# A change to a kernel

A Trainium2 kernel in raw Bass. Each change is traced through the code before it is run; then its result is given, and at the end why.

## The inputs

From the reference program:

~~~python
kernel_name = 'mk_vit_tower_d1_tok_img512_r4_8e197e'
~~~

The reference program's inputs, by name, type and shape:

~~~text
x: float32 [128, 3, 196, 196]
L0_tok_W: float32 [128, 588]
L0_tok_b: float32 [128]
L0_tok_token: float32 [1, 128]
L0_tok_pos: float32 [197, 128]
L0_attn_q_proj: float32 [8, 128, 16]
L0_attn_k_proj: float32 [8, 128, 16]
L0_attn_v_proj: float32 [8, 128, 16]
L0_attn_q_bias: float32 [8, 16]
L0_attn_k_bias: float32 [8, 16]
L0_attn_v_bias: float32 [8, 16]
L0_attn_out_w: float32 [128, 128]
L0_ffn_W1: float32 [128, 128]
L0_ffn_b1: float32 [128]
L0_ffn_W2: float32 [128, 128]
L0_ffn_b2: float32 [128]
~~~

## The kernel

This version passes the check below. Parts that the changes do not touch are left out, as marked.

~~~python
import concourse.bass as bass
from concourse import mybir
from contextlib import ExitStack
F32 = mybir.dt.float32
F32R = mybir.dt.float32r
ALU = mybir.AluOpType
ACT = mybir.ActivationFunctionType
AX = mybir.AxisListType
B, C, IMG, GRID, D, H, DK = 128, 3, 196, 14, 128, 8, 16
PATCH = IMG // GRID
NPATCH = GRID * GRID
SEQ = NPATCH + 1
W = SEQ + 1
PAIRS = B // 2
SHIFTS = 3
ROWS = C * PATCH
STEPS = -(-PATCH // SHIFTS)
XW = 2 * GRID * IMG
TILE = ((0, 100), (100, 98))
LAP = ((0, 100), (98, 100))
KEYS = (100, 97)
G = 2
Q4 = 4
EPS = 1e-5
def vit_kernel(nc, x, wtok, wq, wk, wv, wo, w1, w2, tril_mask, center, mean, ident, pos2, cls_tok, cls_pos,
               cols, vbias, b2, out):
    ctx = ExitStack()
    with ctx:
        def sb(name, shape, dt=F32):
            return ctx.enter_context(nc.sbuf_tensor(name, shape, dt))
        def sem(name):
            return ctx.enter_context(nc.semaphore(name))
        wtok_sb = sb("wtok_sb", [SHIFTS * ROWS, STEPS, D])
        wq_sb = sb("wq_sb", [D, G, 128])
        wk_sb = sb("wk_sb", [D, G, 128])
# ... lines 36 to 55 left out
        mask_lo, mask_hi, one_16 = cols_sb[:, 2:3], cols_sb[:, 3:4], cols_sb[:, 4:5]
# ... lines 57 to 66 left out
        xhat = [sb(f"xhat{i}", [D, 2 * W]) for i in range(2)]
        q_sub = sb("q_sub", [128, G, 2, W], F32R)
        q_hl = [sb(f"q_hl{p}", [128, 2, G, W], F32R) for p in range(2)]
        k_hi = [sb(f"k_hi{p}", [128, 2, G, W], F32R) for p in range(2)]
        k_raw = sb("k_raw", [128, G, 2, W])
# ... lines 72 to 74 left out
        row_max = [sb(f"row_max{m}", [100, 2, G, 128], F32R) for m in range(2)]
        probs = [sb(f"probs{m}", [100, 2, Q4, G * W]) for m in range(2)]
        o_sb = sb("o_sb", [128, G * W])
        inv = sb("inv", [100, 2, G, Q4])
        o_tok = sb("o_tok", [100, 2, D])
        attn = sb("attn", [D, 2, W])
        pool_tick = sb("pool_tick", [128, 2])
        h2 = sb("h2", [D, 2, W])
        gelu = sb("gelu", [D, 2, W])
        out_sb = [sb(f"out_sb{p}", [100, 2, 2, D]) for p in range(2)]
        bank = [ctx.enter_context(nc.psum_tensor(f"bank{n}", [128, 512], F32)) for n in range(8)]
        M = bank[0:4]
        SA, ST = bank[4:6], bank[6:8]
        const_in = sem("const_in")
        pixels_in = [sem(f"pixels_in{p}") for p in range(2)]
        shifts_in = [sem(f"shifts_in{p}") for p in range(2)]
        stored = [sem(f"stored{p}") for p in range(2)]
        setup = sem("setup")
        ticked = sem("ticked")
        tok_done, xc_done = sem("tok_done"), [sem(f"xc_done{i}") for i in range(2)]
        var_done, spread_done = [[sem(f"{s}{i}") for i in range(2)] for s in ("var_done", "spread_done")]
        q_done, k_done, v_done = sem("q_done"), sem("k_done"), sem("v_done")
        score_done = sem("score_done")
        score_t_done = sem("score_t_done")
        max_t_done, pv_done = sem("max_t_done"), sem("pv_done")
        turn_done, unturn_done = sem("turn_done"), sem("unturn_done")
        oproj_done, ffn1_done, ffn2_done = sem("oproj_done"), sem("ffn1_done"), sem("ffn2_done")
        h_ready, h_kept_ready = sem("h_ready"), sem("h_kept_ready")
        sq_ready, var_ready, rstd_ready, xhat_ready = [
            [sem(f"{s}{i}") for i in range(2)] for s in ("sq_ready", "var_ready", "rstd_ready", "xhat_ready")]
        q_hl_ready, k_raw_ready, v_ready = sem("q_hl_ready"), sem("k_raw_ready"), sem("v_ready")
        max_ready = sem("max_ready")
        q_max_ready, attn_ready = sem("q_max_ready"), sem("attn_ready")
        o_ready = sem("o_ready")
        inv_ready, o_tok_ready = sem("inv_ready"), sem("o_tok_ready")
        h2_ready, out_ready, gelu_ready = sem("h2_ready"), sem("out_ready"), sem("gelu_ready")
        q_sub_ready, k_hi_ready = sem("q_sub_ready"), sem("k_hi_ready")
        exp_ready = sem("exp_ready")
        k_lo_ready = sem("k_lo_ready")
        def upto(eng, s, count):
            if not isinstance(count, int) or count > 0:
                eng.wait_ge(s, count)
        def exists(n):
            return not isinstance(n, int) or 0 <= n < PAIRS
        def over_pairs(eng, body):
            for n in range(2):
                body(n, 0, n)
            loops = (PAIRS - 4) // 2
            with eng.Fori(0, loops) as k:
                body(2 * k + 2, k + 1, 0)
                body(2 * k + 3, k + 1, 1)
            for n in range(2 * loops + 2, PAIRS + 2):
                body(n, n // 2, n % 2)
# ... lines 128 to 130 left out
        CONSTS = 16 * (len(consts) + 2)
        SETUP = 13
# ... lines 133 to 148 left out
            def store(n, half, par):
                sp.wait_ge(out_ready, n + 1)
                tokens = out[bass.ds(2 * n, 2), :, :].rearrange("m t d -> t m d")
                for t0, rows, src in ((0, 100, out_sb[par][0:100, :, 0, :]),
                                      (100, 96, out_sb[par][0:96, :, 1, :]),
                                      (196, 1, out_sb[par][96:97, :, 1, :])):
                    sp.dma_start(tokens[t0:t0 + rows, :, :], src).then_inc(stored[par], 16)
# ... lines 156 to 171 left out
                sp.wait_ge(stored[p], 48 * PAIRS // 2)
        @block.gpsimd
        def _(pool):
            def carry_waits(tick):
                upto(pool, ticked, tick)
                nc.gpsimd.tensor_tensor(pool_tick[:, 1:2], pool_tick[:, 0:1], pool_tick[:, 0:1], ALU.add).then_inc(ticked, 1)
            def inverse_deviation(i, n):
                pool.wait_ge(var_ready[i], n + 1)
                nc.gpsimd.tensor_tensor(rstd[i][:, :], var[i][:, :], neg_half[:, :], ALU.pow).then_inc(rstd_ready[i], 1)
            def keep_h(n, par):
                pool.wait_ge(h_ready, n + 1)
                upto(pool, h2_ready, n)
                carry_waits(3 * n + 2)
                nc.gpsimd.tensor_copy(h_kept[:, :, :], h[par][:, :, :]).then_inc(h_kept_ready, 1)
            def low_part_of_k(n, par):
                for g in range(G):
                    pool.wait_ge(k_raw_ready, 2 * n + g + 1)
                    carry_waits(3 * n + g)
                    nc.gpsimd.tensor_scalar(k_lo[par][:, :, g, :], k_raw[:, g, :, :], mask_lo, one_16,
                                            ALU.mult, ALU.add).then_inc(k_lo_ready, 1)
            def pair(n, half, par):
                if exists(n + 1):
                    inverse_deviation(0, n + 1)
                if exists(n):
                    keep_h(n, par)
                if exists(n - 1):
                    inverse_deviation(1, n - 1)
                if exists(n + 1):
                    low_part_of_k(n + 1, 1 - par)
            pool.wait_ge(setup, SETUP)
            inverse_deviation(0, 0)
            low_part_of_k(0, 0)
            over_pairs(pool, pair)
        @block.scalar
        def _(act):
            def copy_and_square(i, n):
                act.wait_ge(xc_done[i], n + 1)
                upto(act, xhat_ready[i], n)
                nc.scalar.activation(xc[i][:, :], M[i][:, 0:2 * W], ACT.Copy)
                nc.scalar.activation(sq[i][:, :], M[i][:, 0:2 * W], ACT.Square).then_inc(sq_ready[i], 1)
            def variance(i, n):
                act.wait_ge(var_done[i], n + 1)
                nc.scalar.activation(var[i][:, :], M[i][0:100, 0:4], ACT.Identity, bias=eps_c[0:100, :])\
                    .then_inc(var_ready[i], 1)
            def q_high(n, g):
                act.wait_ge(q_done, 2 * n + g + 1)
                upto(act, q_hl_ready, 2 * n + g - 1)
                nc.scalar.activation(q_sub[:, g, :, :], M[2 + g][:, 0:2 * W], ACT.Identity,
                                     bias=qb_hi[:, g:g + 1], scale=mask_hi).then_inc(q_sub_ready, 1)
            def k_high(n, par, g):
                act.wait_ge(k_done, 2 * n + g + 1)
                nc.scalar.activation(k_hi[par][:, :, g, :], M[2 * g][:, 0:2 * W], ACT.Identity,
                                     bias=kb[g]).then_inc(k_hi_ready, 1)
            def exp(n, m, u):
                kt, j = divmod(u, Q4)
                act.wait_ge(score_t_done, 16 * n + 8 * m + u + 1)
                nc.scalar.activation(probs[m][0:KEYS[kt], kt, j, :], ST[u % 2][0:KEYS[kt], 0:G * W], ACT.Exp,
                                     scale=DK ** -0.5).then_inc(exp_ready, 1)
            def copy_o(n, m):
                act.wait_ge(pv_done, 2 * n + m + 1)
                upto(act, turn_done, 2 * n + m)
                nc.scalar.activation(o_sb[:, :], M[2][:, 0:G * W], ACT.Copy).then_inc(o_ready, 1)
            def keep_attn(n, m):
                act.wait_ge(unturn_done, 2 * n + m + 1)
                upto(act, oproj_done, n)
                nc.scalar.activation(attn[:, m, :], M[2][:, 0:W], ACT.Copy).then_inc(attn_ready, 1)
            def ffn_gelu(n):
                act.wait_ge(ffn1_done, n + 1)
                nc.scalar.activation(gelu[:, :, :], M[1][:, 0:2 * W], ACT.Gelu, bias=b1_c).then_inc(gelu_ready, 1)
            def pair(n, half, par):
                for s in range(8):
                    if exists(n - 1):
                        exp(n - 1, 1, s)
                    if s == 0 and exists(n - 1):
                        copy_o(n - 1, 0)
                    if s == 2 and exists(n - 1):
                        keep_attn(n - 1, 0)
                    if s == 3 and exists(n - 2):
                        ffn_gelu(n - 2)
                    if s == 7 and exists(n + 1):
                        copy_and_square(0, n + 1)
                for s in range(8, 16):
                    if exists(n):
                        exp(n, 0, s - 8)
                    if s == 8 and exists(n - 1):
                        copy_o(n - 1, 1)
                    if s == 9 and exists(n + 1):
                        variance(0, n + 1)
                    if s == 10 and exists(n - 1):
                        keep_attn(n - 1, 1)
                    if s == 12 and exists(n + 1):
                        q_high(n + 1, 0)
                    if s == 12 and exists(n - 1):
                        copy_and_square(1, n - 1)
                    if s == 13 and exists(n + 1):
                        q_high(n + 1, 1)
                    if s == 13 and exists(n - 1):
                        variance(1, n - 1)
                    if s == 14 and exists(n + 1):
                        k_high(n + 1, 1 - par, 0)
                        k_high(n + 1, 1 - par, 1)
            act.wait_ge(setup, SETUP)
            copy_and_square(0, 0)
            variance(0, 0)
# ... lines 276 to 281 left out
        def _(dve):
            def embed(n, par):
                dve.wait_ge(tok_done, n + 1)
                upto(dve, h_kept_ready, n - 1)
                nc.vector.tensor_tensor(h[par][:, :, 1:SEQ], M[0][:, 0:2 * NPATCH].rearrange("p (m t) -> p m t", m=2),
                                        pos_b[:, :, :], ALU.add).then_inc(h_ready, 1)
            def normalise(i, n):
                dve.wait_ge(spread_done[i], n + 1)
                nc.vector.tensor_tensor(xhat[i][:, :], xc[i][:, :], M[i][:, 0:2 * W], ALU.mult).then_inc(xhat_ready[i], 1)
            def q_split(n, par, g):
                dve.wait_ge(q_sub_ready, 2 * n + g + 1)
                upto(dve, q_max_ready, 2 * n - 2)
                nc.vector.scalar_tensor_tensor(
                    out=q_hl[par][:, :, g, :], in0=M[2 + g][:, 0:2 * W].rearrange("p (m t) -> p m t", m=2),
                    scalar=qb[g], in1=q_sub[:, g, :, :].bitcast(F32), op0=ALU.add, op1=ALU.subtract)\
                    .then_inc(q_hl_ready, 1)
            def k_split(n, par, g):
                dve.wait_ge(k_hi_ready, 2 * n + g + 1)
                upto(dve, k_lo_ready, 2 * n + g - 1)
                nc.vector.scalar_tensor_tensor(
                    out=k_raw[:, g, :, :], in0=M[2 * g][:, 0:2 * W].rearrange("p (m t) -> p m t", m=2),
                    scalar=kb[g], in1=k_hi[par][:, :, g, :].bitcast(F32), op0=ALU.add, op1=ALU.subtract)\
                    .then_inc(k_raw_ready, 1)
            def v_out(n, par):
                dve.wait_ge(v_done, n + 1)
                for kt, rows in enumerate((100, 98)):
                    last = nc.vector.tensor_tensor(
                        v[par][0:rows, :, kt, :, 0:DK],
                        M[3][0:rows, :].rearrange("p (m k h d) -> p m k h d", m=2, k=2, h=H)[:, :, kt, :, :],
                        vb_sb[0:rows, :].rearrange("p (m h d) -> p m h d", m=2, h=H), ALU.add)
                last.then_inc(v_ready, 1)
            def maximum(n, m, u):
                qt, j = divmod(u, Q4)
                rows = TILE[qt][1]
                dve.wait_ge(score_done, 16 * n + 8 * m + u + 1)
                if u == 0:
                    upto(dve, max_t_done, 2 * n + m - 1)
                nc.vector.reduce_max(row_max[m][0:rows, qt, :, 32 * j + DK:32 * j + DK + 1],
                                     SA[u % 2][0:rows, 0:G * W].rearrange("p (g t) -> p g t", g=G)[:, :, 0:SEQ],
                                     AX.X).then_inc(max_ready, 1)
            def add_max(n, par, m):
                dve.wait_ge(max_t_done, 2 * n + m + 1)
                nc.vector.scalar_tensor_tensor(
                    out=q_max[m][:, :], in0=q_hl[par][:, m, :, :].rearrange("p g t -> p (g t)").bitcast(F32),
                    scalar=mask_lo, in1=(M[3], M[0])[m][:, 0:G * W], op0=ALU.mult, op1=ALU.add)\
                    .then_inc(q_max_ready, 1)
            def divide(n, m):
                dve.wait_ge(turn_done, 2 * n + m + 1)
                turned = M[2][0:100, :].rearrange("p (t g j r) -> p t g j r", t=2, g=G, j=Q4)
                upto(dve, o_tok_ready, 2 * n + m)
                nc.vector.reciprocal(inv[:, :, :, :], turned[:, :, :, :, DK]).then_inc(inv_ready, 1)
                dve.wait_ge(inv_ready, 2 * n + m + 1)
                nc.vector.tensor_tensor(
                    o_tok[:, :, :].rearrange("p t (h d) -> p (t h) d", d=DK),
                    M[2][0:100, :].rearrange("p (a r) -> p a r", r=32)[:, :, 0:DK],
                    inv[:, :, :, :].rearrange("p t g j -> p (t g j)").unsqueeze(2).to_broadcast([100, 16, DK]),
                    ALU.mult).then_inc(o_tok_ready, 1)
            def residual(n):
                dve.wait_ge(oproj_done, n + 1)
                dve.wait_ge(h_kept_ready, n + 1)
                nc.vector.tensor_tensor(h2[:, :, :], M[1][:, 0:2 * W].rearrange("p (m t) -> p m t", m=2), h_kept[:, :, :],
                                        ALU.add).then_inc(h2_ready, 1)
            def output(n, half, par):
                dve.wait_ge(ffn2_done, n + 1)
                upto(dve, stored[par], 48 * half)
                for tt, rows in enumerate(KEYS):
                    last = nc.vector.tensor_tensor(
                        out_sb[par][0:rows, :, tt, :],
                        M[1][0:rows, :].rearrange("p (m t d) -> p m t d", m=2, t=2)[:, :, tt, :],
                        b2_sb[0:rows, 0:2 * D].rearrange("p (m d) -> p m d", m=2), ALU.add)
                last.then_inc(out_ready, 1)
            def pair(n, half, par):
                if exists(n - 1):
                    add_max(n - 1, 1 - par, 1)
                for s in range(8):
                    if exists(n):
                        maximum(n, 0, s)
                    if s == 1 and exists(n - 1):
                        divide(n - 1, 0)
                    if s == 5 and exists(n + 1):
                        embed(n + 1, 1 - par)
                    if s == 6 and exists(n - 2):
                        output(n - 2, half - 1, par)
                if exists(n):
                    add_max(n, par, 0)
                for s in range(8, 16):
                    if exists(n):
                        maximum(n, 1, s - 8)
                    if s == 9 and exists(n - 1):
                        divide(n - 1, 1)
                    if s == 11 and exists(n + 1):
                        normalise(0, n + 1)
                    if s == 11 and exists(n - 1):
                        residual(n - 1)
                    if s == 12 and exists(n + 1):
                        q_split(n + 1, 1 - par, 0)
                    if s == 13 and exists(n + 1):
                        q_split(n + 1, 1 - par, 1)
                    if s == 14 and exists(n + 1):
                        k_split(n + 1, 1 - par, 0)
                        k_split(n + 1, 1 - par, 1)
                    if s == 15 and exists(n + 1):
                        v_out(n + 1, 1 - par)
                    if s == 15 and exists(n - 1):
                        normalise(1, n - 1)
            nc.vector.memset(pool_tick[:, :], 0.0).then_inc(setup, 1)
            nc.vector.memset(neg_half[:, :], -0.5).then_inc(setup, 1)
            dve.wait_ge(const_in, CONSTS)
            nc.vector.tensor_tensor(w1_sb[:, :], w1_raw[:, :], tril_sb[:, :], ALU.mult).then_inc(setup, 1)
            nc.vector.tensor_tensor(w2_sb[:, :], w2_raw[:, :], tril_sb[:, :], ALU.mult).then_inc(setup, 1)
            nc.vector.tensor_scalar(neg_ident[:, :], ident_sb[:, 0:100], -1.0, None, ALU.mult).then_inc(setup, 1)
            nc.vector.tensor_scalar(pos_b[:, :, :], pos_raw[:, :, :], tok_b, None, ALU.add).then_inc(setup, 1)
            nc.vector.tensor_scalar(qb_hi[:, :], cols_sb[:, 5:7], mask_hi, None, ALU.mult).then_inc(setup, 1)
            for p in range(2):
                nc.vector.memset(h[p][:, :, W - 1:W], 0.0)
# ... lines 397 to 412 left out
        def _(pe):
            mm = nc.tensor.matmul
            def embed(n, half, par, t):
                rows = min(SHIFTS, PATCH - SHIFTS * t) * ROWS
                if t == 0:
                    pe.wait_ge(shifts_in[par], 32 * (half + 1))
                    if isinstance(n, int) and n == 1:
                        pe.wait_ge(k_raw_ready, 1)
                    else:
                        upto(pe, q_max_ready, 2 * n - 2)
                view = pixels[par][:, :].rearrange("p (r j q) -> p r j q", j=GRID, q=PATCH)
                last = mm(M[0][:, 0:2 * NPATCH], wtok_sb[0:rows, t, :], view[0:rows, :, :, SHIFTS * t],
                          start=t == 0, stop=t == STEPS - 1)
                if t == STEPS - 1:
                    last.then_inc(tok_done, 1)
            def centre(i, ready, tokens, n):
                pe.wait_ge(ready, n + 1)
                mm(M[i][:, 0:2 * W], center_sb[:, :], tokens[:, :, :], start=True, stop=True).then_inc(xc_done[i], 1)
            def variance(i, n):
                pe.wait_ge(sq_ready[i], n + 1)
                for m in range(2):
                    for tt, (t0, rows) in enumerate(LAP):
                        c = 2 * m + tt
                        last = mm(M[i][0:rows, c:c + 1], sq[i][:, m * W + t0:m * W + t0 + rows], mean_sb[:, 0:1],
                                  start=True, stop=True)
                last.then_inc(var_done[i], 1)
            def spread_deviation(i, n):
                pe.wait_ge(rstd_ready[i], n + 1)
                for m in range(2):
                    for tt, (t0, rows) in enumerate(LAP):
                        c = 2 * m + tt
                        last = mm(M[i][:, m * W + t0:m * W + t0 + rows], rstd[i][0:rows, c:c + 1].to_broadcast([rows, D]),
                                  ident_sb[0:rows, 0:rows], is_transpose=True, start=True, stop=True)
                last.then_inc(spread_done[i], 1)
            def project_q(n, g):
                pe.wait_ge(xhat_ready[0], n + 1)
                if g == 0:
                    upto(pe, attn_ready, 2 * n - 2)
                else:
                    upto(pe, q_max_ready, 2 * n - 1)
                mm(M[2 + g][:, 0:2 * W], wq_sb[:, g, :], xhat[0][:, :], start=True, stop=True).then_inc(q_done, 1)
            def project_k(n, g):
                if g == 1:
                    pe.wait_ge(q_hl_ready, 2 * n + 1)
                mm(M[2 * g][:, 0:2 * W], wk_sb[:, g, :], xhat[0][:, :], start=True, stop=True).then_inc(k_done, 1)
            def project_v(n):
                pe.wait_ge(q_hl_ready, 2 * n + 2)
                for m in range(2):
                    for kt, (t0, rows) in enumerate(TILE):
                        c = (2 * m + kt) * D
                        last = mm(M[3][0:rows, c:c + D], xhat[0][:, m * W + t0:m * W + t0 + rows], wv_sb[:, :],
                                  start=True, stop=True)
                last.then_inc(v_done, 1)
            def scores(n, par, m, u):
                unit = 16 * n + 8 * m + u
                qt, j = divmod(u, Q4)
                t0, rows = TILE[qt]
                r = slice(32 * j, 32 * j + 32)
                if m == 0 and u == 0:
                    pe.wait_ge(q_hl_ready, 2 * n + 2)
                    pe.wait_ge(k_hi_ready, 2 * n + 2)
                upto(pe, max_ready, unit - 1)
                for g in range(G):
                    last = mm(SA[u % 2][0:rows, g * W:(g + 1) * W], q_hl[par][r, m, g, t0:t0 + rows],
                              k_hi[par][r, m, g, :], start=True, stop=True)
                last.then_inc(score_done, 1)
            def transpose_max(n, m):
                pe.wait_ge(max_ready, 16 * n + 8 * m + 8)
                if m == 0:
                    pe.wait_ge(v_ready, n + 1)
                elif exists(n + 1):
                    pe.wait_ge(k_raw_ready, 2 * n + 3)
                for qt, (t0, rows) in enumerate(TILE):
                    for g in range(G):
                        last = mm((M[3], M[0])[m][:, g * W + t0:g * W + t0 + rows], row_max[m][0:rows, qt, g, :],
                                  neg_ident[0:rows, 0:rows], start=True, stop=True)
                last.then_inc(max_t_done, 1)
            def scores_t(n, par, m, u):
                unit = 16 * n + 8 * m + u
                kt, j = divmod(u, Q4)
                t0, rows = TILE[kt][0], KEYS[kt]
                r = slice(32 * j, 32 * j + 32)
                if u == 0:
                    pe.wait_ge(k_lo_ready, 2 * n + 2)
                    pe.wait_ge(q_max_ready, 2 * n + m + 1)
                upto(pe, exp_ready, unit - 1)
                for g in range(G):
                    c = slice(g * W, (g + 1) * W)
                    mm(ST[u % 2][0:rows, c], k_hi[par][r, m, g, t0:t0 + rows], q_hl[par][r, m, g, :],
                       start=True, stop=False)
                    last = mm(ST[u % 2][0:rows, c], k_lo[par][r, m, g, t0:t0 + rows], q_max[m][r, c],
                              start=False, stop=True)
                last.then_inc(score_t_done, 1)
            def weigh_v(n, par, m):
                pe.wait_ge(exp_ready, 16 * n + 8 * m + 8)
                if m == 1:
                    pe.wait_ge(attn_ready, 2 * n + 1)
                elif exists(n + 1):
                    pe.wait_ge(k_raw_ready, 2 * n + 4)
                for g in range(G):
                    for kt in range(2):
                        for j in range(Q4):
                            last = mm(M[2][32 * j:32 * j + 32, g * W:(g + 1) * W],
                                      v[par][0:KEYS[kt], m, kt, 4 * g + j, :],
                                      probs[m][0:KEYS[kt], kt, j, g * W:(g + 1) * W],
                                      start=kt == 0, stop=kt == 1)
                last.then_inc(pv_done, 1)
            def turn_output(n, m):
                pe.wait_ge(o_ready, 2 * n + m + 1)
                for g in range(G):
                    for tt, (t0, rows) in enumerate(LAP):
                        c = (G * tt + g) * 128
                        last = mm(M[2][0:rows, c:c + 128], o_sb[:, g * W + t0:g * W + t0 + rows], ident_sb[:, :],
                                  is_transpose=True, start=True, stop=True)
                last.then_inc(turn_done, 1)
            def turn_back(n, m):
                pe.wait_ge(o_tok_ready, 2 * n + m + 1)
                for tt, (t0, rows) in enumerate(LAP):
                    last = mm(M[2][:, t0:t0 + rows], o_tok[0:rows, tt, :], ident_sb[0:rows, 0:rows],
                              is_transpose=True, start=True, stop=True)
                last.then_inc(unturn_done, 1)
            def project_out(n):
                pe.wait_ge(attn_ready, 2 * n + 2)
                upto(pe, out_ready, n)
                last = mm(M[1][:, 0:2 * W], wo_sb[:, :], attn[:, :, :], start=True, stop=True)
                last.then_inc(oproj_done, 1)
            def ffn1(n):
                pe.wait_ge(xhat_ready[1], n + 1)
                mm(M[1][:, 0:2 * W], w1_sb[:, :], xhat[1][:, :], start=True, stop=True).then_inc(ffn1_done, 1)
            def ffn2(n, m):
                if m == 0:
                    pe.wait_ge(gelu_ready, n + 1)
                for tt, (t0, _) in enumerate(TILE):
                    rows = KEYS[tt]
                    dst = M[1][0:rows, (2 * m + tt) * D:(2 * m + tt + 1) * D]
                    mm(dst, h2[:, m, t0:t0 + rows], ident_sb[:, :], is_transpose=True, start=True, stop=False)
                    last = mm(dst, gelu[:, m, t0:t0 + rows], w2_sb[:, :], start=False, stop=True)
                if m == 1:
                    last.then_inc(ffn2_done, 1)
            def pair(n, half, par):
                half_next = half if par == 0 else half + 1
                if exists(n - 1):
                    transpose_max(n - 1, 1)
                for s in range(8):
                    if exists(n):
                        scores(n, par, 0, s)
                    if exists(n - 1):
                        scores_t(n - 1, 1 - par, 1, s)
                    if s == 0 and exists(n - 1):
                        weigh_v(n - 1, 1 - par, 0)
                    if s == 1 and exists(n - 1):
                        turn_output(n - 1, 0)
                    if s == 2 and exists(n - 1):
                        turn_back(n - 1, 0)
                    if 1 <= s <= STEPS and exists(n + 1):
                        embed(n + 1, half_next, 1 - par, s - 1)
                    if s == 3 and exists(n - 2):
                        ffn1(n - 2)
                    if s in (5, 6) and exists(n - 2):
                        ffn2(n - 2, s - 5)
                    if s == 7 and exists(n + 1):
                        centre(0, h_ready, h[1 - par], n + 1)
                if exists(n):
                    transpose_max(n, 0)
                for s in range(8, 16):
                    if exists(n):
                        scores(n, par, 1, s - 8)
                        scores_t(n, par, 0, s - 8)
                    if s == 8 and exists(n - 1):
                        weigh_v(n - 1, 1 - par, 1)
                    if s == 9 and exists(n - 1):
                        turn_output(n - 1, 1)
                    if s == 9 and exists(n + 1):
                        variance(0, n + 1)
                    if s == 10 and exists(n - 1):
                        turn_back(n - 1, 1)
                    if s == 11 and exists(n + 1):
                        spread_deviation(0, n + 1)
                    if s == 11 and exists(n - 1):
                        project_out(n - 1)
                    if s == 12 and exists(n + 1):
                        project_q(n + 1, 0)
                    if s == 12 and exists(n - 1):
                        centre(1, h2_ready, h2, n - 1)
                    if s == 13 and exists(n + 1):
                        project_q(n + 1, 1)
                    if s == 13 and exists(n - 1):
                        variance(1, n - 1)
                    if s == 14 and exists(n + 1):
                        project_k(n + 1, 0)
                        project_k(n + 1, 1)
                    if s == 15 and exists(n - 1):
                        spread_deviation(1, n - 1)
                    if s == 15 and exists(n + 1):
                        project_v(n + 1)
            pe.wait_ge(setup, SETUP)
            for t in range(STEPS):
                embed(0, 0, 0, t)
# ... lines 611 to 629 left out
    def twice(w):
        w = np.asarray(w).reshape(G, Q4, D, DK).transpose(2, 0, 1, 3)
        return c(np.stack([w, w], axis=3).reshape(D, G, 128))
    def twice_bias(b):
        b = np.asarray(b).reshape(G, Q4, DK)
        return np.stack([b, b], axis=2).reshape(G, 128).transpose(1, 0)
# ... lines 636 to 664 left out
def kernel(**inputs):
# ... lines 666 to 671 left out
    for name, a in _layout(inputs).items():
        a = _np.ascontiguousarray(a)
        arrays[f"in_{name}"] = a
        args[name] = nc.dram_tensor(f"in_{name}", a.shape, _mybir.dt.from_np(a.dtype), kind="ExternalInput").ap()
    out = nc.dram_tensor("out_0", (B, SEQ, D), F32, kind="ExternalOutput").ap()
# ... lines 677 to 680 left out
~~~

## The check

Each version is built for the chip and then run in the instruction-level simulator with its race detector on. The run must end, and the outputs must be finite and agree with the reference within bounds. A version can fail by a data race, a semaphore race, a deadlock, NaN or inf, wrong values, a read of memory that it has not written, or a refusal by the build. The simulator fills memory that was never written with NaN and refuses most reads of bytes that still belong to an earlier tile.

## Change 1, to the kernel above

~~~diff
--- before.py
+++ after.py
@@ -22,6 +22,7 @@
 G = 2
 Q4 = 4
 EPS = 1e-5
+LAG = 10
 def vit_kernel(nc, x, wtok, wq, wk, wv, wo, w1, w2, tril_mask, center, mean, ident, pos2, cls_tok, cls_pos,
                cols, vbias, b2, out):
     ctx = ExitStack()
@@ -85,6 +86,7 @@
         bank = [ctx.enter_context(nc.psum_tensor(f"bank{n}", [128, 512], F32)) for n in range(8)]
         M = bank[0:4]
         SA, ST = bank[4:6], bank[6:8]
+        Q_BANK, K_BANK = (M[1], M[3]), (M[0], M[1])
         const_in = sem("const_in")
         pixels_in = [sem(f"pixels_in{p}") for p in range(2)]
         shifts_in = [sem(f"shifts_in{p}") for p in range(2)]
@@ -114,6 +116,8 @@
         def upto(eng, s, count):
             if not isinstance(count, int) or count > 0:
                 eng.wait_ge(s, count)
+        def transposed_unit(n, s):
+            return (n - 1, *divmod(s + 16 - LAG, 8)) if s < LAG else (n, *divmod(s - LAG, 8))
         def exists(n):
             return not isinstance(n, int) or 0 <= n < PAIRS
         def over_pairs(eng, body):
@@ -190,13 +194,12 @@
                     nc.gpsimd.tensor_scalar(k_lo[par][:, :, g, :], k_raw[:, g, :, :], mask_lo, one_16,
                                             ALU.mult, ALU.add).then_inc(k_lo_ready, 1)
             def pair(n, half, par):
+                if exists(n - 1):
+                    keep_h(n - 1, 1 - par)
+                if exists(n - 2):
+                    inverse_deviation(1, n - 2)
                 if exists(n + 1):
                     inverse_deviation(0, n + 1)
-                if exists(n):
-                    keep_h(n, par)
-                if exists(n - 1):
-                    inverse_deviation(1, n - 1)
-                if exists(n + 1):
                     low_part_of_k(n + 1, 1 - par)
             pool.wait_ge(setup, SETUP)
             inverse_deviation(0, 0)
@@ -216,11 +219,11 @@
             def q_high(n, g):
                 act.wait_ge(q_done, 2 * n + g + 1)
                 upto(act, q_hl_ready, 2 * n + g - 1)
-                nc.scalar.activation(q_sub[:, g, :, :], M[2 + g][:, 0:2 * W], ACT.Identity,
+                nc.scalar.activation(q_sub[:, g, :, :], Q_BANK[g][:, 0:2 * W], ACT.Identity,
                                      bias=qb_hi[:, g:g + 1], scale=mask_hi).then_inc(q_sub_ready, 1)
             def k_high(n, par, g):
                 act.wait_ge(k_done, 2 * n + g + 1)
-                nc.scalar.activation(k_hi[par][:, :, g, :], M[2 * g][:, 0:2 * W], ACT.Identity,
+                nc.scalar.activation(k_hi[par][:, :, g, :], K_BANK[g][:, 0:2 * W], ACT.Identity,
                                      bias=kb[g]).then_inc(k_hi_ready, 1)
             def exp(n, m, u):
                 kt, j = divmod(u, Q4)
@@ -239,37 +242,31 @@
                 act.wait_ge(ffn1_done, n + 1)
                 nc.scalar.activation(gelu[:, :, :], M[1][:, 0:2 * W], ACT.Gelu, bias=b1_c).then_inc(gelu_ready, 1)
             def pair(n, half, par):
-                for s in range(8):
+                for s in range(16):
+                    p, m, u = transposed_unit(n, s)
+                    if exists(p):
+                        exp(p, m, u)
+                    if exists(n - 2):
+                        if s == 2:
+                            copy_and_square(1, n - 2)
+                        if s == 3:
+                            variance(1, n - 2)
+                        if s == 6:
+                            ffn_gelu(n - 2)
                     if exists(n - 1):
-                        exp(n - 1, 1, s)
-                    if s == 0 and exists(n - 1):
-                        copy_o(n - 1, 0)
-                    if s == 2 and exists(n - 1):
-                        keep_attn(n - 1, 0)
-                    if s == 3 and exists(n - 2):
-                        ffn_gelu(n - 2)
-                    if s == 7 and exists(n + 1):
-                        copy_and_square(0, n + 1)
-                for s in range(8, 16):
-                    if exists(n):
-                        exp(n, 0, s - 8)
-                    if s == 8 and exists(n - 1):
-                        copy_o(n - 1, 1)
-                    if s == 9 and exists(n + 1):
-                        variance(0, n + 1)
-                    if s == 10 and exists(n - 1):
-                        keep_attn(n - 1, 1)
-                    if s == 12 and exists(n + 1):
-                        q_high(n + 1, 0)
-                    if s == 12 and exists(n - 1):
-                        copy_and_square(1, n - 1)
-                    if s == 13 and exists(n + 1):
-                        q_high(n + 1, 1)
-                    if s == 13 and exists(n - 1):
-                        variance(1, n - 1)
-                    if s == 14 and exists(n + 1):
-                        k_high(n + 1, 1 - par, 0)
-                        k_high(n + 1, 1 - par, 1)
+                        if s in (5, 11):
+                            copy_o(n - 1, s // 8)
+                        if s in (7, 13):
+                            keep_attn(n - 1, s // 8)
+                    if exists(n + 1):
+                        if s == 7:
+                            copy_and_square(0, n + 1)
+                        if s == 8:
+                            variance(0, n + 1)
+                        if s in (11, 12):
+                            q_high(n + 1, s - 11)
+                        if s in (13, 14):
+                            k_high(n + 1, 1 - par, s - 13)
             act.wait_ge(setup, SETUP)
             copy_and_square(0, 0)
             variance(0, 0)
@@ -292,14 +289,14 @@
                 dve.wait_ge(q_sub_ready, 2 * n + g + 1)
                 upto(dve, q_max_ready, 2 * n - 2)
                 nc.vector.scalar_tensor_tensor(
-                    out=q_hl[par][:, :, g, :], in0=M[2 + g][:, 0:2 * W].rearrange("p (m t) -> p m t", m=2),
+                    out=q_hl[par][:, :, g, :], in0=Q_BANK[g][:, 0:2 * W].rearrange("p (m t) -> p m t", m=2),
                     scalar=qb[g], in1=q_sub[:, g, :, :].bitcast(F32), op0=ALU.add, op1=ALU.subtract)\
                     .then_inc(q_hl_ready, 1)
             def k_split(n, par, g):
                 dve.wait_ge(k_hi_ready, 2 * n + g + 1)
                 upto(dve, k_lo_ready, 2 * n + g - 1)
                 nc.vector.scalar_tensor_tensor(
-                    out=k_raw[:, g, :, :], in0=M[2 * g][:, 0:2 * W].rearrange("p (m t) -> p m t", m=2),
+                    out=k_raw[:, g, :, :], in0=K_BANK[g][:, 0:2 * W].rearrange("p (m t) -> p m t", m=2),
                     scalar=kb[g], in1=k_hi[par][:, :, g, :].bitcast(F32), op0=ALU.add, op1=ALU.subtract)\
                     .then_inc(k_raw_ready, 1)
             def v_out(n, par):
@@ -323,7 +320,7 @@
                 dve.wait_ge(max_t_done, 2 * n + m + 1)
                 nc.vector.scalar_tensor_tensor(
                     out=q_max[m][:, :], in0=q_hl[par][:, m, :, :].rearrange("p g t -> p (g t)").bitcast(F32),
-                    scalar=mask_lo, in1=(M[3], M[0])[m][:, 0:G * W], op0=ALU.mult, op1=ALU.add)\
+                    scalar=mask_lo, in1=M[3][:, 0:G * W], op0=ALU.mult, op1=ALU.add)\
                     .then_inc(q_max_ready, 1)
             def divide(n, m):
                 dve.wait_ge(turn_done, 2 * n + m + 1)
@@ -351,39 +348,34 @@
                         b2_sb[0:rows, 0:2 * D].rearrange("p (m d) -> p m d", m=2), ALU.add)
                 last.then_inc(out_ready, 1)
             def pair(n, half, par):
-                if exists(n - 1):
-                    add_max(n - 1, 1 - par, 1)
-                for s in range(8):
+                for s in range(16):
+                    if s == 1 and exists(n - 1):
+                        add_max(n - 1, 1 - par, 1)
+                    if s == 9 and exists(n):
+                        add_max(n, par, 0)
                     if exists(n):
-                        maximum(n, 0, s)
-                    if s == 1 and exists(n - 1):
-                        divide(n - 1, 0)
-                    if s == 5 and exists(n + 1):
-                        embed(n + 1, 1 - par)
-                    if s == 6 and exists(n - 2):
-                        output(n - 2, half - 1, par)
-                if exists(n):
-                    add_max(n, par, 0)
-                for s in range(8, 16):
-                    if exists(n):
-                        maximum(n, 1, s - 8)
-                    if s == 9 and exists(n - 1):
-                        divide(n - 1, 1)
-                    if s == 11 and exists(n + 1):
-                        normalise(0, n + 1)
-                    if s == 11 and exists(n - 1):
-                        residual(n - 1)
-                    if s == 12 and exists(n + 1):
-                        q_split(n + 1, 1 - par, 0)
-                    if s == 13 and exists(n + 1):
-                        q_split(n + 1, 1 - par, 1)
-                    if s == 14 and exists(n + 1):
-                        k_split(n + 1, 1 - par, 0)
-                        k_split(n + 1, 1 - par, 1)
-                    if s == 15 and exists(n + 1):
-                        v_out(n + 1, 1 - par)
-                    if s == 15 and exists(n - 1):
-                        normalise(1, n - 1)
+                        maximum(n, s // 8, s % 8)
+                    if exists(n - 2):
+                        if s == 0:
+                            residual(n - 2)
+                        if s == 5:
+                            normalise(1, n - 2)
+                        if s == 9:
+                            output(n - 2, half - 1, par)
+                    if exists(n - 1):
+                        if s in (6, 12):
+                            divide(n - 1, s // 8)
+                    if exists(n + 1):
+                        if s == 4:
+                            embed(n + 1, 1 - par)
+                        if s == 10:
+                            normalise(0, n + 1)
+                        if s in (11, 12):
+                            q_split(n + 1, 1 - par, s - 11)
+                        if s in (13, 14):
+                            k_split(n + 1, 1 - par, s - 13)
+                        if s == 15:
+                            v_out(n + 1, 1 - par)
             nc.vector.memset(pool_tick[:, :], 0.0).then_inc(setup, 1)
             nc.vector.memset(neg_half[:, :], -0.5).then_inc(setup, 1)
             dve.wait_ge(const_in, CONSTS)
@@ -416,10 +408,7 @@
                 rows = min(SHIFTS, PATCH - SHIFTS * t) * ROWS
                 if t == 0:
                     pe.wait_ge(shifts_in[par], 32 * (half + 1))
-                    if isinstance(n, int) and n == 1:
-                        pe.wait_ge(k_raw_ready, 1)
-                    else:
-                        upto(pe, q_max_ready, 2 * n - 2)
+                    upto(pe, k_raw_ready, 2 * n - 1)
                 view = pixels[par][:, :].rearrange("p (r j q) -> p r j q", j=GRID, q=PATCH)
                 last = mm(M[0][:, 0:2 * NPATCH], wtok_sb[0:rows, t, :], view[0:rows, :, :, SHIFTS * t],
                           start=t == 0, stop=t == STEPS - 1)
@@ -447,14 +436,14 @@
             def project_q(n, g):
                 pe.wait_ge(xhat_ready[0], n + 1)
                 if g == 0:
-                    upto(pe, attn_ready, 2 * n - 2)
+                    upto(pe, out_ready, n - 2)
                 else:
                     upto(pe, q_max_ready, 2 * n - 1)
-                mm(M[2 + g][:, 0:2 * W], wq_sb[:, g, :], xhat[0][:, :], start=True, stop=True).then_inc(q_done, 1)
+                mm(Q_BANK[g][:, 0:2 * W], wq_sb[:, g, :], xhat[0][:, :], start=True, stop=True).then_inc(q_done, 1)
             def project_k(n, g):
                 if g == 1:
                     pe.wait_ge(q_hl_ready, 2 * n + 1)
-                mm(M[2 * g][:, 0:2 * W], wk_sb[:, g, :], xhat[0][:, :], start=True, stop=True).then_inc(k_done, 1)
+                mm(K_BANK[g][:, 0:2 * W], wk_sb[:, g, :], xhat[0][:, :], start=True, stop=True).then_inc(k_done, 1)
             def project_v(n):
                 pe.wait_ge(q_hl_ready, 2 * n + 2)
                 for m in range(2):
@@ -481,10 +470,10 @@
                 if m == 0:
                     pe.wait_ge(v_ready, n + 1)
                 elif exists(n + 1):
-                    pe.wait_ge(k_raw_ready, 2 * n + 3)
+                    pe.wait_ge(v_ready, n + 2)
                 for qt, (t0, rows) in enumerate(TILE):
                     for g in range(G):
-                        last = mm((M[3], M[0])[m][:, g * W + t0:g * W + t0 + rows], row_max[m][0:rows, qt, g, :],
+                        last = mm(M[3][:, g * W + t0:g * W + t0 + rows], row_max[m][0:rows, qt, g, :],
                                   neg_ident[0:rows, 0:rows], start=True, stop=True)
                 last.then_inc(max_t_done, 1)
             def scores_t(n, par, m, u):
@@ -503,20 +492,18 @@
                     last = mm(ST[u % 2][0:rows, c], k_lo[par][r, m, g, t0:t0 + rows], q_max[m][r, c],
                               start=False, stop=True)
                 last.then_inc(score_t_done, 1)
-            def weigh_v(n, par, m):
-                pe.wait_ge(exp_ready, 16 * n + 8 * m + 8)
-                if m == 1:
-                    pe.wait_ge(attn_ready, 2 * n + 1)
-                elif exists(n + 1):
-                    pe.wait_ge(k_raw_ready, 2 * n + 4)
-                for g in range(G):
-                    for kt in range(2):
-                        for j in range(Q4):
-                            last = mm(M[2][32 * j:32 * j + 32, g * W:(g + 1) * W],
-                                      v[par][0:KEYS[kt], m, kt, 4 * g + j, :],
-                                      probs[m][0:KEYS[kt], kt, j, g * W:(g + 1) * W],
-                                      start=kt == 0, stop=kt == 1)
-                last.then_inc(pv_done, 1)
+            def weigh_v(n, par, m, g):
+                if g == 0:
+                    pe.wait_ge(exp_ready, 16 * n + 8 * m + 8)
+                    upto(pe, attn_ready, 2 * n + m)
+                for kt in range(2):
+                    for j in range(Q4):
+                        last = mm(M[2][32 * j:32 * j + 32, g * W:(g + 1) * W],
+                                  v[par][0:KEYS[kt], m, kt, 4 * g + j, :],
+                                  probs[m][0:KEYS[kt], kt, j, g * W:(g + 1) * W],
+                                  start=kt == 0, stop=kt == 1)
+                if g == 1:
+                    last.then_inc(pv_done, 1)
             def turn_output(n, m):
                 pe.wait_ge(o_ready, 2 * n + m + 1)
                 for g in range(G):
@@ -533,7 +520,10 @@
                 last.then_inc(unturn_done, 1)
             def project_out(n):
                 pe.wait_ge(attn_ready, 2 * n + 2)
-                upto(pe, out_ready, n)
+                if exists(n + 2):
+                    pe.wait_ge(k_raw_ready, 2 * n + 6)
+                else:
+                    pe.wait_ge(out_ready, n)
                 last = mm(M[1][:, 0:2 * W], wo_sb[:, :], attn[:, :, :], start=True, stop=True)
                 last.then_inc(oproj_done, 1)
             def ffn1(n):
@@ -551,60 +541,53 @@
                     last.then_inc(ffn2_done, 1)
             def pair(n, half, par):
                 half_next = half if par == 0 else half + 1
-                if exists(n - 1):
-                    transpose_max(n - 1, 1)
-                for s in range(8):
+                for s in range(16):
                     if exists(n):
-                        scores(n, par, 0, s)
+                        scores(n, par, s // 8, s % 8)
+                    if s == 1 and exists(n - 1):
+                        transpose_max(n - 1, 1)
+                    if s == 9 and exists(n):
+                        transpose_max(n, 0)
+                    if s == 5 and exists(n - 2):
+                        spread_deviation(1, n - 2)
+                    if s == 10 and exists(n + 1):
+                        spread_deviation(0, n + 1)
+                    p, m, u = transposed_unit(n, s)
+                    if exists(p):
+                        scores_t(p, par if s >= LAG else 1 - par, m, u)
+                    if exists(n + 1):
+                        if s < STEPS:
+                            embed(n + 1, half_next, 1 - par, s)
+                        if s == 7:
+                            centre(0, h_ready, h[1 - par], n + 1)
+                        if s == 8:
+                            variance(0, n + 1)
+                        if s in (11, 12):
+                            project_q(n + 1, s - 11)
+                        if s in (13, 14):
+                            project_k(n + 1, s - 13)
+                        if s == 15:
+                            project_v(n + 1)
                     if exists(n - 1):
-                        scores_t(n - 1, 1 - par, 1, s)
-                    if s == 0 and exists(n - 1):
-                        weigh_v(n - 1, 1 - par, 0)
-                    if s == 1 and exists(n - 1):
-                        turn_output(n - 1, 0)
-                    if s == 2 and exists(n - 1):
-                        turn_back(n - 1, 0)
-                    if 1 <= s <= STEPS and exists(n + 1):
-                        embed(n + 1, half_next, 1 - par, s - 1)
-                    if s == 3 and exists(n - 2):
-                        ffn1(n - 2)
-                    if s in (5, 6) and exists(n - 2):
-                        ffn2(n - 2, s - 5)
-                    if s == 7 and exists(n + 1):
-                        centre(0, h_ready, h[1 - par], n + 1)
-                if exists(n):
-                    transpose_max(n, 0)
-                for s in range(8, 16):
-                    if exists(n):
-                        scores(n, par, 1, s - 8)
-                        scores_t(n, par, 0, s - 8)
-                    if s == 8 and exists(n - 1):
-                        weigh_v(n - 1, 1 - par, 1)
-                    if s == 9 and exists(n - 1):
-                        turn_output(n - 1, 1)
-                    if s == 9 and exists(n + 1):
-                        variance(0, n + 1)
-                    if s == 10 and exists(n - 1):
-                        turn_back(n - 1, 1)
-                    if s == 11 and exists(n + 1):
-                        spread_deviation(0, n + 1)
-                    if s == 11 and exists(n - 1):
-                        project_out(n - 1)
-                    if s == 12 and exists(n + 1):
-                        project_q(n + 1, 0)
-                    if s == 12 and exists(n - 1):
-                        centre(1, h2_ready, h2, n - 1)
-                    if s == 13 and exists(n + 1):
-                        project_q(n + 1, 1)
-                    if s == 13 and exists(n - 1):
-                        variance(1, n - 1)
-                    if s == 14 and exists(n + 1):
-                        project_k(n + 1, 0)
-                        project_k(n + 1, 1)
-                    if s == 15 and exists(n - 1):
-                        spread_deviation(1, n - 1)
-                    if s == 15 and exists(n + 1):
-                        project_v(n + 1)
+                        if s in (4, 5):
+                            weigh_v(n - 1, 1 - par, 0, s - 4)
+                        if s in (10, 11):
+                            weigh_v(n - 1, 1 - par, 1, s - 10)
+                        if s in (6, 12):
+                            turn_output(n - 1, s // 8)
+                        if s in (7, 13):
+                            turn_back(n - 1, s // 8)
+                    if exists(n - 2):
+                        if s == 0:
+                            project_out(n - 2)
+                        if s == 2:
+                            centre(1, h2_ready, h2, n - 2)
+                        if s == 3:
+                            variance(1, n - 2)
+                        if s == 6:
+                            ffn1(n - 2)
+                        if s in (8, 9):
+                            ffn2(n - 2, s - 8)
             pe.wait_ge(setup, SETUP)
             for t in range(STEPS):
                 embed(0, 0, 0, t)
~~~

### Trace

**Step 1. The hunks in order.**
- `LAG = 10`, `Q_BANK = (M[1], M[3])`, `K_BANK = (M[0], M[1])` and `transposed_unit` are new.
- Pool `pair`: `keep_h` goes from pair n to n-1. `inverse_deviation(1, ·)` goes from n-1 to n-2. Touches `h_kept`, `rstd`, `k_lo` and `ticked`.
- ACT: q and k reads move to the new banks. `pair` becomes one 16-step loop with `exp` lagged by 10.
- DVE: q and k splits use the new banks, and `add_max` reads only `M[3]`. `residual`, `normalise(1)` and `output` run for n-2.
- PE: waits change in `embed`, `project_q`, `transpose_max`, `weigh_v` and `project_out`. `weigh_v` is split by g, and the schedule is rebuilt.

**Step 2. Pool order and its own counter.** The helper bodies are not in the diff. `carry_waits(tick)` runs `upto(pool, ticked, tick)` and then a tensor_tensor that does `.then_inc(ticked, 1)`. Its users are `carry_waits(3 * n + 2)` in `keep_h` and `carry_waits(3 * n + g)` in `low_part_of_k`.

The old order has these tick waits:
- prologue `low_part_of_k(0, 0)`: 0, 1
- pair 0: `keep_h(0)` 2, then `low_part_of_k(1)` 3, 4
- pair 1: `keep_h(1)` 5, then 6, 7

Each wait equals the number of ticks already issued, so the numbering encodes the issue order.

The new order has these:
- prologue: 0, 1, leaving `ticked` at 2
- pair 0: `exists(-1)` and `exists(-2)` are false, so neither `keep_h` nor `inverse_deviation(1, ·)` is issued. `inverse_deviation(0, 1)` follows, then `low_part_of_k(1, 1)` with g = 0, whose wait is 3·1 + 0 = 3

Only two ticks have been issued. Question: can a third arrive from elsewhere? Among the printed lines only `carry_waits` increments `ticked`. The next one Pool could give without this wait is `keep_h(0)`, now in pair 1 and behind the blocked instruction on the same queue. The tick of `low_part_of_k(1)` itself comes after its own wait. So Pool waits for 3 while the counter stays at 2.

The left-out lines hold setup, loads and prologues. The old waits matched the Pool-only count exactly, which fits having no other incrementer.

**Step 3. Does Pool get that far?** Pair 0's work ahead of the stop is traced here.
- PE `embed(1)` at s = 0..4 waits for `k_raw_ready` 1, given by `k_split(0, 0)`, the last reader of `M[0]`.
- DVE `embed(1)` at s = 4 needs `tok_done` 2. Its `h_kept_ready` count is 0, so that wait is skipped.
- PE `centre` at s = 7, ACT `copy_and_square` at s = 7, PE and ACT `variance` at s = 8 give `var_ready[0]` 2. ACT has no `exp` before s = 10, because p = -1.
- Pool's `inverse_deviation(0, 1)` then completes, and `spread_deviation(0, 1)` at s = 10 runs.
- PE `transpose_max(0, 0)` at s = 9 needs `max_ready` 8 and `v_ready` 1. DVE has done eight maxima by then, and its `add_max` waits for `max_t_done` 1. No cycle arises.
- `normalise(0, 1)`, `project_q(1, ·)`, `q_high`, `q_split`, `project_k(1, ·)` and `k_high` follow. `k_split(1, 0)` needs `k_lo_ready` 1, already given by the prologue.

So `k_raw_ready` reaches 3, Pool passes `wait_ge(k_raw_ready, 3)`, and it stops at `ticked` 3.

**Step 4. Does the stop spread?** `k_split(1, 1)` needs only `k_lo_ready` 2, so pair 1 begins. DVE `embed(2)` at s = 4 of pair 1 waits for `h_kept_ready` 1. That comes only from `keep_h(0)`, behind Pool's stopped wait. DVE stops, and PE and ACT starve: `scores(1, …)` need further `max_ready`, and `centre(0, …, 2)` needs `h_ready` 3. No output is ever stored, because `output(0)` lies in pair 2. The final store waits on SP cannot be met.

**Step 5. Could a race be met before the stop?** The rebuilt bank accesses of the prologue and pair 0:
- `M[1]`: `project_q(1, 0)` has no effective `out_ready` wait (count -1). The last reader is `k_split(0, 1)`. Pool's `low_part_of_k(0)` waited for `k_raw_ready` 2 before giving `k_lo_ready` 2, and PE waits for `k_lo_ready` 2 in `scores_t(0, …)` at s = 10, ahead of s = 11. Ordered.
- `M[1]` within a pair: `project_k(n, 1)` waits for `q_hl_ready` 2n+1. The DVE split itself waited for `q_sub_ready`, so both readers are done.
- `M[3]`: `transpose_max(0, 0)` follows `v_ready` 1. `project_q(1, 1)` waits for `q_max_ready` 1, the reader `add_max(0, 0)`. `project_v(1)` waits for `q_hl_ready` 4.
- `M[0]`: `project_k(1, 0)` comes after the `xhat_ready[0]` 2 wait, hence after `normalise` read it.
- `q_sub`: `q_high(1, 0)` waits for `q_hl_ready` 1, and `q_high(1, 1)` for 2, so the earlier readers are done.

In pair 1, `transpose_max(0, 1)` waits for `v_ready` 2 before it reuses `M[3]`. `weigh_v(0, …)` at s = 4 is the first use of `M[2]` by the attention chain. No race is found on the way to the stop.

**Step 6. Later places, briefly.** `project_out(n)` waits for `k_raw_ready` 2n+6, meaning both k splits of pair n+2, issued in pair n+1. It runs at s = 0 of pair n+2, so the order is consistent. `keep_h(n - 1, 1 - par)` in pair n precedes `embed(n + 1)`, which waits for `h_kept_ready` n, so the data dependency is sound. Only the tick numbers were left at the old order. Operand kinds are unchanged: Pool still touches SBUF only, and the bank moves keep the shapes.

**Step 7. Weighing.** The certain fault is Pool's self-wait: `carry_waits(3)` in `low_part_of_k(1)` with `ticked` at 2, because the tick numbered 2 now belongs to an instruction queued behind it. It is met in pair 0 on every schedule and needs no particular timing. The forecast is a hang, with Pool stopped first and then DVE at `embed(2)`. The small remaining doubt is an unseen increment of `ticked`.

Verdict before the run: it deadlocks (chance of passing: 3 in 100).

### Result

The version deadlocked.

~~~text
DeadlockException: Deadlock detected!
simulate(): machine quiescent with 50 timeline(s) still parked — deadlock:
  core 0 I-1034: parked on SemWait { wait: SyncWait { sync_type: semaphore, id: 129, ant_name: Some("h_kept_ready"), wait_mode: sem_ge_imm, wait_value: Some(1), wait_reg: None }, receive_overhead_ns: 7 }
  core 0 I-1772: parked on SemWait { wait: SyncWait { sync_type: semaphore, id: 141, ant_name: Some("max_ready"), wait_mode: sem_ge_imm, wait_value: Some(22), wait_reg: None }, receive_overhead_ns: 29 }
[cut]
~~~

## Trying a fix

Steps 2 to 4 found it: `h_kept_ready` 1 is DVE `embed(2)` behind Pool's tick 3; `max_ready` 22 is PE unit 23 with 21 maxima given. Each tick must count earlier ticks; `low_part_of_k(0)` has no predecessor pair, and `keep_h(63)` has no intervening k ticks.

~~~diff
--- before.py
+++ after.py
@@ -186,10 +186,10 @@
                 pool.wait_ge(h_ready, n + 1)
                 upto(pool, h2_ready, n)
-                carry_waits(3 * n + 2)
+                carry_waits(3 * n + 4 if exists(n + 1) else 3 * n + 2)
                 nc.gpsimd.tensor_copy(h_kept[:, :, :], h[par][:, :, :]).then_inc(h_kept_ready, 1)
             def low_part_of_k(n, par):
                 for g in range(G):
                     pool.wait_ge(k_raw_ready, 2 * n + g + 1)
-                    carry_waits(3 * n + g)
+                    carry_waits(3 * n - 1 + g if exists(n - 1) else g)
                     nc.gpsimd.tensor_scalar(k_lo[par][:, :, g, :], k_raw[:, g, :, :], mask_lo, one_16,
                                             ALU.mult, ALU.add).then_inc(k_lo_ready, 1)
~~~

The waits become 0, 1; 2, 3; 4, 5, 6; 7, 8, 9, and so on. At the end `keep_h(62)` waits for 190 and `keep_h(63)` for 191, each equal to the ticks issued before it. Pool can then release `embed(2)`. The risk lies in the rebuilt schedule beyond pair 1, which the first run never reached, and in loads and prologues left out. The printed bank reuses recount as ordered, so passing is likely. Chance of passing: 85 in 100.

The patched version passed the check.

The pass confirms the recount, the symbolic middle and both ends together; neither edit was run alone, and the patched version was not run on a chip. It cures the fault: every Pool wait on `ticked` again equals the ticks issued before it, so no order is added beyond that chain and no part of the change is given up. The forecast's doubt about left-out loads and prologues did not materialise in this run.

## Why change 1 failed

The rule comes from the code: a wait whose only increment sits later on the same queue cannot be met. Before the change, Pool's `pair` issued `keep_h(n)` ahead of `low_part_of_k(n + 1)`, the order that `3 * n + 2` and `3 * n + g` encode, and that protected these lines. A chip (not run) would hang too, since Pool cannot pass the wait.

The trace in hindsight. Step 2 decided it, with the counts 2 against 3, and step 4 followed the stop to `embed(2)` and to PE held on `max_ready`; both hold. The doubt in step 7, an unseen increment of `ticked`, is answered by the first run: a third tick from elsewhere would have let Pool pass and reach `keep_h(0)`. The trace did not count the tail, where `keep_h(PAIRS - 1)` has no `low_part_of_k` between it and the one before; the patched version gives it a count of its own. The checks of banks in step 5 agree with the patched version, which keeps those accesses and passes.

To carry over. When instructions on one queue are reordered, recount every wait on a counter that the same queue increments: numbers such as `3 * n + 2` encode the old issue order even when the helper bodies are untouched.
